# A change to a kernel

A Trainium2 kernel in Tile. Each change is traced through the code before it is run; then its result is given, and at the end why.

## The inputs

From the reference program:

~~~python
kernel_name = 'mk_adj_resnorm_d4_adj_128_b6d986'
~~~

The reference program's inputs, by name, type and shape:

~~~text
x: float32 [16, 1024, 128]
adj: float32 [16, 1024, 1024]
nodemask: bool [16, 1024]
L0_gnn_Wv: float32 [128, 128]
L0_gnn_bv: float32 [128]
L0_gnn_Wk: float32 [128, 128]
L0_gnn_bk: float32 [128]
L0_gnn_Wq: float32 [128, 128]
L0_gnn_bq: float32 [128]
L1_gnn_W: float32 [256, 128]
L1_gnn_b: float32 [128]
L2_gnn_W1: float32 [128, 256]
L2_gnn_b1: float32 [256]
L2_gnn_W2: float32 [256, 128]
L2_gnn_b2: float32 [128]
L2_gnn_eps: float32 [1]
L3_gnn_Wr1: float32 [128, 128]
L3_gnn_Wx1: float32 [128, 128]
L3_gnn_b1: float32 [128]
L3_gnn_g1: float32 [128]
L3_gnn_be1: float32 [128]
L3_gnn_Wr2: float32 [128, 128]
L3_gnn_Wx2: float32 [128, 128]
L3_gnn_b2: float32 [128]
L3_gnn_g2: float32 [128]
L3_gnn_be2: float32 [128]
L3_gnn_Wr3: float32 [128, 128]
L3_gnn_Wx3: float32 [128, 128]
L3_gnn_b3: float32 [128]
L3_gnn_g3: float32 [128]
L3_gnn_be3: float32 [128]
L3_gnn_Wl: float32 [384, 128]
L3_gnn_bl: float32 [128]
~~~

## The kernel

This version passes the check below.

~~~python
from contextlib import ExitStack
import numpy as np
import concourse.bass as bass
from concourse import mybir
from concourse._compat import with_exitstack
from concourse.masks import make_identity
F32 = mybir.dt.float32
F32R = mybir.dt.float32r
BF = mybir.dt.bfloat16
F8 = mybir.dt.float8e4
U8 = mybir.dt.uint8
AF = mybir.ActivationFunctionType
ALU = mybir.AluOpType
PSUM = bass.MemoryType.PSUM
DRAM = bass.MemoryType.DRAM
B, N, D, H2 = 16, 1024, 128, 256
P = 128
T = N // P
GS = 7
CH = 126
GC = CH // GS
NG = -(-N // GS)
TG = 21
R, G = 32, 4
K, Q = N // R, B // G
FAR = 2.0**16
LOWEST = -(2.0**100)
MAGIC = 2.0**23
CLAMP_HI = 90000000000000.0
PENALTY = 2.0**100
LN_EPS = 1e-5
def subset_tables():
    s = np.arange(P)
    lit = np.zeros((CH, GC, P), np.float32)
    for j in range(CH):
        lit[j, j // GS] = np.where((s >> (j % GS)) & 1, 1.0, -1.0)
    size = sum((s >> k) & 1 for k in range(GS))
    return lit, (1.0 - size).astype(np.float32).reshape(P, 1)
@with_exitstack
def tile_graph_layers(ctx: ExitStack, tc, a, out):
    nc = tc.nc
    x, adj, adjT = a["x"], a["adj"], a["adjT"]
    halves = (slice(0, 512), slice(512, 1024))
    consts = ctx.enter_context(tc.tile_pool(name="consts", bufs=1))
    dram = ctx.enter_context(tc.tile_pool(name="dram", bufs=1, space=DRAM))
    small = ctx.enter_context(tc.tile_pool(name="small", bufs=3))
    psum = ctx.enter_context(tc.tile_pool(name="psum", bufs=2, space=PSUM))
    def wide(name, tag="wide", bufs=2):
        return psum.tile([P, N], F32, tag=tag, name=name, bufs=bufs)
    def bank(name, dtype=F32):
        return psum.tile([P, 2048 // (2 if dtype == BF else 4)], dtype, tag="bank", name=name, bufs=2)
    ident = consts.tile([P, P], F32, name="ident")
    make_identity(nc, ident)
    ident_b = consts.tile([P, P], BF, name="ident_b")
    make_identity(nc, ident_b)
    penalty = consts.tile([P, P], BF, name="penalty")
    nc.vector.tensor_scalar_mul(penalty, ident, PENALTY)
    ones = consts.tile([P, P], F32, name="ones")
    nc.vector.memset(ones, 1.0)
    ones_b = consts.tile([P, P], BF, name="ones_b")
    nc.vector.memset(ones_b, 1.0)
    mhalf = consts.tile([P, T], F32, name="mhalf")
    nc.vector.memset(mhalf, -0.5)
    lit = consts.tile([CH, GC, P], F8, name="lit")
    nc.gpsimd.dma_start(out=lit, in_=a["lit"])
    one_less = consts.tile([P, 1], F32, name="one_less")
    nc.sync.dma_start(out=one_less, in_=a["one_less"])
    def weight(name, shape=(P, P), how=None, pool=consts):
        t = pool.tile(list(shape), F32, name="w_" + name)
        src = a[name] if how is None else a[name].rearrange(how[0], **how[1])
        nc.scalar.dma_start(out=t, in_=src)
        return t
    def column(name, n=1, pool=consts):
        return weight(name, (P, n), ("(c p) -> p c", {"p": P}), pool)
    def row(name, pool=consts):
        return weight(name, (1, P), ("(o f) -> o f", {"o": 1}), pool)
    WqT, WkT, WvT = (weight(f"L0_gnn_W{c}T") for c in "qkv")
    bq, bk, bv = column("L0_gnn_bq"), column("L0_gnn_bk"), row("L0_gnn_bv")
    W01 = weight("L1_gnn_W", (P, 2, P), ("(c p) o -> p c o", {"p": P}))
    b01 = column("L1_gnn_b")
    Wd = consts.tile([P, P], F32, name="Wd")
    nc.vector.tensor_sub(Wd, W01[:, 0, :], W01[:, 1, :])
    W1, b1 = weight("L2_gnn_W1", (P, H2)), column("L2_gnn_b1", 2)
    W2 = weight("L2_gnn_W2", (P, 2, P), ("(c p) o -> p c o", {"p": P}))
    b2 = row("L2_gnn_b2")
    eps1 = consts.tile([P, 1], F32, name="eps1")
    nc.scalar.dma_start(out=eps1, in_=a["L2_gnn_eps"].partition_broadcast(P))
    nc.vector.tensor_scalar_add(eps1, eps1, 1.0)
    half_mask = consts.tile([B, N], F32, name="half_mask")
    nc.gpsimd.dma_start(out=half_mask, in_=a["nodemask"])
    nm = consts.tile([P, T, B], F32, name="nm")
    pm = bank("pm")
    for t in range(T):
        nc.tensor.transpose(pm[:, t * B:(t + 1) * B], half_mask[:, t * P:(t + 1) * P], ident[:B, :B])
    nc.vector.tensor_copy(nm.rearrange("p t b -> p (t b)"), pm[:, :T * B])
    nc.vector.tensor_scalar(half_mask, half_mask, 0.5, None, op0=ALU.mult)
    half_rows = consts.tile([P, K, Q], F32, name="half_rows")
    for b in range(B):
        q, g = divmod(b, G)
        nc.gpsimd.dma_start(out=half_rows[g * R:(g + 1) * R, :, q],
                            in_=a["nodemask"][b].rearrange("(k r) -> r k", r=R))
    nc.vector.tensor_scalar(half_rows, half_rows, 0.5, None, op0=ALU.mult)
    of_graph = consts.tile([P, G], F32, name="of_graph")
    nc.vector.tensor_reduce(of_graph, ident.rearrange("p (g r) -> p g r", g=G), axis=mybir.AxisListType.X, op=ALU.add)
    above = consts.tile([P, Q, R], BF, name="above")
    nc.vector.memset(above, 1.0)
    running = consts.tile([P, Q, R], BF, name="running")
    nc.vector.memset(running, 1.0)
    nc.vector.memset(running[:, :, 0:1], 0.0)
    for g in range(G):
        nc.gpsimd.affine_select(out=above[g * R:(g + 1) * R], in_=above[g * R:(g + 1) * R], pattern=[[0, Q], [1, R]],
                                compare_op=ALU.is_gt, fill=0.0, base=0, channel_multiplier=-1)
    of_row = consts.tile([P, R], F32, name="of_row")
    nc.vector.tensor_reduce(of_row, ident.rearrange("p (g r) -> p r g", g=G), axis=mybir.AxisListType.X, op=ALU.add)
    X = {}
    x3 = [dram.tile([P, T, D], F32, name=f"x3_{b}") for b in range(B)]
    removed = dram.tile([K, P, Q, N], BF, name="removed")
    removed_T = dram.tile([K, P, Q, N], BF, name="removed_T")
    def transposed(dst, src):
        for h in range(2):
            p = bank("ptr")
            for t in range(4):
                nc.tensor.transpose(p[:, t * P:(t + 1) * P], src[:, 4 * h + t, :], ident)
            nc.scalar.copy(dst[:, halves[h]], p)
    def product(lhsT, rhs, name):
        p = wide(name)
        for s in halves:
            nc.tensor.matmul(p[:, s], lhsT, rhs[:, s], start=True, stop=True)
        return p
    def layernorm(dst, src):
        st = small.tile([P, T, 6], F32, name="ln_st")
        for t in range(T):
            nc.vector.bn_stats(out=st[:, t, :], in_=src[:, t, :])
        mv = small.tile([P, 4, T], F32, name="ln_mv")
        mean, apart, var, rs = (mv[:, i, :] for i in range(4))
        gp = nc.gpsimd
        gp.tensor_add(mean, st[:, :, 1], st[:, :, 4])
        gp.tensor_sub(apart, st[:, :, 1], st[:, :, 4])
        gp.tensor_scalar(mean, mean, -0.5, 0.0, op0=ALU.mult, op1=ALU.add)
        gp.tensor_mul(apart, apart, apart)
        gp.tensor_add(var, st[:, :, 2], st[:, :, 5])
        gp.tensor_scalar(var, var, 1.0 / D, LN_EPS, op0=ALU.mult, op1=ALU.add)
        gp.tensor_scalar(apart, apart, 0.25, 0.0, op0=ALU.mult, op1=ALU.add)
        gp.tensor_add(var, var, apart)
        gp.tensor_tensor(rs, var, mhalf, op=ALU.pow)
        gp.tensor_mul(mean, mean, rs)
        for t in range(T):
            gp.tensor_scalar(dst[:, t, :], src[:, t, :], rs[:, t:t + 1], mean[:, t:t + 1],
                             op0=ALU.mult, op1=ALU.add)
    def split(pool, src, left):
        parts = [pool.tile([P, T, D], BF, name=f"part{k}") for k in range(3)]
        for k in range(3):
            nc.scalar.copy(parts[k], left if k else src)
            if k < 2:
                nc.vector.tensor_sub(left, left if k else src, parts[k])
        return parts
    def aggregate(parts, m, name):
        p = wide(name)
        for s in halves:
            for c in range(T):
                for k in range(3):
                    nc.tensor.matmul(p[:, s], parts[k][:, c, :], m[:, c, s],
                                     start=(c == 0 and k == 0), stop=(c == T - 1 and k == 2))
        return p
    def layers_012():
        apool = es.enter_context(tc.tile_pool(name="apool", bufs=1))
        w4 = es.enter_context(tc.tile_pool(name="w4", bufs=1))
        dil = es.enter_context(tc.tile_pool(name="dil", bufs=1))
        w2 = es.enter_context(tc.tile_pool(name="w2", bufs=1))
        def attention(b, An):
            xT = w4.tile([P, N], F32, name="xT")
            transposed(xT, X[b])
            qT = w4.tile([P, N], F32, name="qT")
            kT = w4.tile([P, N], F32, name="kT")
            for w, bias, dst in ((WqT, bq, qT), (WkT, bk, kT)):
                nc.scalar.activation(dst, product(w, xT, "pqk"), AF.Relu, bias=bias)
            nc.gpsimd.tensor_scalar(kT, kT, -1.0, 0.0, op0=ALU.mult, op1=ALU.add)
            v = w4.tile([P, T, D], F32, name="v")
            pv = wide("pv").rearrange("p (t d) -> p t d", d=D)
            for t in range(T):
                nc.tensor.matmul(pv[:, t, :], xT[:, t * P:(t + 1) * P], WvT, start=True, stop=False)
                nc.tensor.matmul(pv[:, t, :], ones[0:1, :], bv, start=False, stop=True)
            nc.scalar.activation(v, pv, AF.Relu)
            yield
            y = w4.tile([P, T, D], F32, name="y")
            for t in range(T):
                off = w4.tile([P, N], BF, name="off", tag="pen")
                nc.scalar.activation(off, An[:, t, :], AF.Identity, bias=ones[:, 0:1], scale=-1.0)
                psc = wide("psc")
                for s in halves:
                    nc.tensor.matmul(psc[:, s], qT[:, t * P:(t + 1) * P], kT[:, s], start=True, stop=False)
                    nc.tensor.matmul(psc[:, s], penalty, off[:, s], start=False, stop=True)
                e = w4.tile([P, N], F32, name="e", bufs=2)
                top = small.tile([P, 1], F32, name="top")
                nc.vector.tensor_scalar(e, psc, -CLAMP_HI, None, op0=ALU.max, op1=ALU.min, accum_out=top)
                total = small.tile([P, 1], F32, name="total")
                nc.scalar.activation(e, e, AF.Exp, bias=top, scale=-1.0, accum_out=total)
                eT = w4.tile([P, T, P], F32, name="eT")
                for h in range(2):
                    p = bank("pe")
                    for c in range(4):
                        nc.tensor.transpose(p[:, c * P:(c + 1) * P],
                                            e[:, (4 * h + c) * P:(4 * h + c + 1) * P], ident)
                    nc.scalar.copy(eT[:, 4 * h:4 * h + 4, :].rearrange("p c i -> p (c i)"), p)
                pav = bank("pav")
                for c in range(T):
                    nc.tensor.matmul(pav[:, :D], eT[:, c, :], v[:, c, :], start=(c == 0), stop=(c == T - 1))
                share = small.tile([P, 1], F32, name="share")
                nc.vector.reciprocal(share, total)
                nc.vector.scalar_tensor_tensor(y[:, t, :], pav[:, :D], share, X[b][:, t, :],
                                               op0=ALU.mult, op1=ALU.add)
                yield
            layernorm(X[b], y)
        def project(b):
            xT = w4.tile([P, N], F32, name="xT1")
            transposed(xT, X[b])
            q = w4.tile([P, NG * GS], F32, name="q", bufs=2)
            nc.scalar.copy(q[:, :N], product(W01[:, 1, :], xT, "pq"))
            nc.vector.memset(q[:, N:], LOWEST)
            p = w4.tile([P, N], F32, name="p", bufs=2)
            nc.scalar.activation(p, product(Wd, xT, "pp"), AF.Identity, bias=b01)
            return q, p
        last = done = None
        def look_up(g, best, parts, hot):
            pg = wide("pg")
            for s in halves:
                for k, part in enumerate(parts):
                    nc.tensor.matmul(pg[:, s], part, hot[:, s], start=(k == 0), stop=(k == 1))
            if g == 0:
                return nc.vector.tensor_copy(best, pg).ins
            return nc.vector.tensor_max(best, best, pg).ins
        def max_conv(b, q, p, AT, between):
            nonlocal last, done
            qg = q.rearrange("o (g s) -> o g s", s=GS)
            best = w4.tile([P, N], F32, name="best", bufs=2)
            for g0 in range(0, NG, TG):
                sub = w2.tile([P, TG, P], F32, name="sub")
                nc.vector.memset(sub[:, :, 0:1], LOWEST)
                for k in range(GS):
                    n = 1 << k
                    nc.vector.tensor_max(sub[:, :, n:2 * n], sub[:, :, 0:n],
                                         qg[:, g0:g0 + TG, k:k + 1].to_broadcast([P, TG, n]))
                for g in range(g0, g0 + TG):
                    at = (g - g0) % 3
                    if at == 0:
                        pt = bank("pt")
                        for k in range(3):
                            nc.tensor.transpose(pt[:, k * P:(k + 1) * P], sub[:, g - g0 + k, :], ident)
                        high = w2.tile([P, 3 * P], F32R, name="high", bufs=2)
                        nc.scalar.copy(high, pt[:, :3 * P])
                        low = w2.tile([P, 3 * P], F32R, name="low", bufs=2)
                        nc.vector.tensor_sub(low, pt[:, :3 * P], high.bitcast(F32))
                    c, r = divmod(g, GC)
                    hot = w2.tile([P, N], F32R, name="hot", bufs=2)
                    for s in halves:
                        pm = psum.tile([P, 512], F32, tag="subset", name="pm", bufs=2)
                        nc.tensor.matmul(pm, lit[:, r, :], AT[c][:, s], start=True, stop=True)
                        nc.scalar.activation(hot[:, s], pm, AF.Relu, bias=one_less)
                    if last is not None:
                        done = look_up(*last)
                    last = g, best, [t[:, at * P:(at + 1) * P] for t in (high, low)], hot
                    between(g, done)
            return best
        def finish(b, best, p):
            nonlocal last
            if last is not None and last[1] is best:
                look_up(*last)
                last = None
            nc.vector.tensor_add(best, best, p)
            nc.scalar.activation(best, best, AF.Relu)
            y = w4.tile([P, T, D], F32, name="y1", tag="xT1")
            for h in range(2):
                pt = bank("ph")
                for t in range(4):
                    nc.tensor.transpose(pt[:, t * P:(t + 1) * P],
                                        best[:, (4 * h + t) * P:(4 * h + t + 1) * P], ident)
                nc.vector.tensor_add(y[:, 4 * h:4 * h + 4, :], X[b][:, 4 * h:4 * h + 4, :],
                                     pt.rearrange("p (t d) -> p t d", d=D))
            layernorm(X[b], y)
        def gin(b, An):
            xT = w4.tile([P, N], F32, name="xT")
            transposed(xT, X[b])
            parts = split(w2, X[b], w4.tile([P, T, D], F32, name="left", tag="e", bufs=2))
            yield
            pa = aggregate(parts, An, "pa")
            hT = w4.tile([P, N], F32, name="hT", tag="pen")
            nc.vector.scalar_tensor_tensor(hT, xT, eps1, pa, op0=ALU.mult, op1=ALU.add)
            yield
            zT = []
            for k, name in ((0, "qT"), (1, "kT")):
                z = w4.tile([P, N], F32, name=name)
                nc.scalar.activation(z, product(W1[:, k * P:(k + 1) * P], hT, "pz"), AF.Relu, bias=b1[:, k:k + 1])
                zT.append(z)
                yield
            py = wide("py").rearrange("p (t d) -> p t d", d=D)
            y = w4.tile([P, T, D], F32, name="y")
            for t in range(T):
                nc.tensor.matmul(py[:, t, :], ones[0:1, :], b2, start=True, stop=False)
                for k in range(2):
                    nc.tensor.matmul(py[:, t, :], zT[k][:, t * P:(t + 1) * P], W2[:, k, :],
                                     start=False, stop=(k == 1))
                nc.vector.scalar_tensor_tensor(y[:, t, :], py[:, t, :], nm[:, t, b:b + 1], X[b][:, t, :],
                                               op0=ALU.mult, op1=ALU.add)
            yield
            layernorm(X[b], y)
            nc.sync.dma_start(out=x3[b], in_=X[b])
        def dilation():
            adj_q = adj.rearrange("(q g) n m -> g n q m", g=G)
            axis = mybir.AxisListType.X
            hit = dil.tile([B, R, R], BF, name="hit")
            nc.gpsimd.memset(hit, 0.0)
            def load(k):
                own = slice(k * R, (k + 1) * R)
                E = dil.tile([P, Q, N], U8, name="E", bufs=2)
                for g in range(G):
                    nc.gpsimd.dma_start(out=E[g * R:(g + 1) * R], in_=adj_q[g, own])
                gone_T = None
                if k > 1:
                    gone_T = dil.tile([P, Q, N], BF, name="gone_T")
                    for q in range(Q):
                        nc.sync.dma_start(out=gone_T[:, q, :(k - 1) * R],
                                          in_=removed_T[k, :, q, :(k - 1) * R])
                counts = dil.tile([P, 5, Q], F32, name="counts", bufs=2)
                nc.gpsimd.memset(counts, 0.0)
                V = dil.tile([B, R, R], BF, name="V", bufs=2)
                return E, V, gone_T, counts
            def prepare(k, E, V, gone_T, counts):
                own = slice(k * R, (k + 1) * R)
                square = dil.tile([P, Q, R], BF, name="square")
                nc.vector.tensor_copy(square, E[:, :, own])
                square_T = dil.tile([P, Q, R], BF, name="square_T")
                nc.vector.transpose(square_T.rearrange("p q m -> p (q m)"), square.rearrange("p q m -> p (q m)"))
                upper = dil.tile([P, Q, R], BF, name="upper")
                nc.vector.tensor_mul(upper, square, above)
                nc.vector.tensor_reduce(counts[:, 3, :], square, axis=axis, op=ALU.add)
                yield
                U = dil.tile([P, Q, R], BF, name="U")
                nc.vector.tensor_tensor_scan(U.rearrange("p q m -> p (q m)"), running.rearrange("p q m -> p (q m)"),
                                             upper.rearrange("p q m -> p (q m)"), 0.0, op0=ALU.mult, op1=ALU.add)
                nc.vector.tensor_copy(counts[:, 4, :], U[:, :, R - 1])
                nc.vector.tensor_sub(counts[:, 3, :], counts[:, 3, :], counts[:, 4, :])
                nc.vector.tensor_mul(upper, upper, square_T)
                far = dil.tile([P, Q, R], F32, name="far")
                nc.vector.scalar_tensor_tensor(far, U, FAR, upper, op0=ALU.add, op1=ALU.mult)
                Vp = dil.tile([P, Q, R], BF, name="Vp")
                nc.vector.tensor_scalar(Vp, far, -1.0, FAR, op0=ALU.mult, op1=ALU.add)
                Vd = dram.tile([B, R, R], BF, name=f"above{k}")
                for g in range(G):
                    nc.sync.dma_start(out=Vd.rearrange("(q g) n m -> g n q m", g=G)[g], in_=Vp[g * R:(g + 1) * R])
                nc.sync.dma_start(out=V, in_=Vd)
                yield
                for q in range(Q):
                    if k > 1:
                        nc.vector.scalar_tensor_tensor(
                            E[:, q, :(k - 1) * R], E[:, q, :(k - 1) * R], 1.0, gone_T[:, q, :(k - 1) * R],
                            op0=ALU.mult, op1=ALU.is_gt, accum_out=counts[:, 0, q:q + 1])
                    if k < K - 1:
                        junk = dil.tile([P, N], U8, name="junk")
                        nc.scalar.activation(junk[:, :N - (k + 1) * R], E[:, q, (k + 1) * R:], AF.Copy,
                                             accum_out=counts[:, 1, q:q + 1])
                    yield
            now, last_T = load(0), None
            for _ in prepare(0, *now):
                pass
            for k in range(K):
                E, V, _, counts = now
                own = slice(k * R, (k + 1) * R)
                if k:
                    prev = slice((k - 1) * R, k * R)
                    nc.vector.tensor_tensor(E[:, :, prev], E[:, :, prev], last_T[:, :, 0, :], op=ALU.is_gt)
                    nc.vector.tensor_reduce(counts[:, 2, :], E[:, :, prev], axis=axis, op=ALU.add)
                spread = dil.tile([P, 5, Q, G], F32, name="spread")
                nc.vector.tensor_mul(spread, counts.unsqueeze(3).to_broadcast([P, 5, Q, G]),
                                     of_graph.unsqueeze(1).unsqueeze(1).to_broadcast([P, 5, Q, G]))
                p = bank("pc")
                for c, slots in enumerate(((0, 2, 3), (1, 4))):
                    for i in slots:
                        nc.tensor.matmul(p[:B, c * R:(c + 1) * R], spread[:, i].rearrange("p q g -> p (q g)"), of_row,
                                         start=(i == slots[0]), stop=(i == slots[-1]))
                yield 1
                low = dil.tile([B, R], F32, name="low_counts")
                nc.vector.tensor_copy(low, p[:B, 0:R])
                rest = dil.tile([B, R], F32, name="rest")
                nc.vector.scalar_tensor_tensor(rest, p[:B, R:2 * R], 0.5, half_mask[:, own], op0=ALU.add, op1=ALU.mult)
                if k + 1 < K:
                    following = load(k + 1)
                    ahead = prepare(k + 1, *following)
                yield 1
                gp = nc.gpsimd
                for n in range(R - 1):
                    if n % 4 == 3 and k + 1 < K:
                        next(ahead, None)
                    m = slice(k * R + n, k * R + n + 1)
                    mine = low[:, n:n + 1]
                    sc = small.tile([B, 6], F32, name="sc")
                    half, sf, none, at, to = (sc[:, i:i + 1] for i in range(5))
                    gp.tensor_scalar(half, mine, half_mask[:, m], rest[:, n:n + 1], op0=ALU.mult, op1=ALU.add)
                    gp.tensor_scalar(sf, half, MAGIC, -MAGIC, op0=ALU.add, op1=ALU.add)
                    gp.tensor_scalar(sf, half, 5.5, sf, op0=ALU.is_gt, op1=ALU.mult)
                    gp.tensor_scalar(none, half, 1.0, FAR, op0=ALU.is_le, op1=ALU.mult)
                    gp.tensor_sub(at, mine, sf)
                    gp.tensor_scalar(to, at, sf, none, op0=ALU.subtract, op1=ALU.subtract)
                    last = small.tile([B, R], F32, name="last_rank")
                    gp.tensor_scalar(hit[:, n, n + 1:], V[:, n, n + 1:], at, None, op0=ALU.is_equal)
                    gp.tensor_scalar(last[:, n + 1:], V[:, n, n + 1:], to, None, op0=ALU.is_le)
                    gp.tensor_add(hit[:, n, n + 1:], hit[:, n, n + 1:], last[:, n + 1:])
                    gp.tensor_sub(low[:, n + 1:], low[:, n + 1:], hit[:, n, n + 1:])
                    yield 1.6
                hit_d = dram.tile([B, R, R], BF, name=f"hit{k}")
                nc.sync.dma_start(out=hit_d, in_=hit)
                hit_p = dil.tile([P, Q, R], BF, name="hit_p")
                for g in range(G):
                    nc.sync.dma_start(out=hit_p[g * R:(g + 1) * R],
                                      in_=hit_d.rearrange("(q g) n m -> g n q m", g=G)[g])
                yield B * NG / K - 61.1
                hit_T = dil.tile([P, Q, R], BF, name="hit_T")
                nc.vector.transpose(hit_T.rearrange("p q m -> p (q m)"), hit_p.rearrange("p q m -> p (q m)"))
                nc.vector.tensor_tensor(E[:, :, own], E[:, :, own], hit_T, op=ALU.is_gt)
                nc.vector.tensor_reduce(counts[:, 3, :], E[:, :, own], axis=axis, op=ALU.add)
                num = dil.tile([P, Q], F32, name="num")
                nc.vector.tensor_reduce(num, counts[:, 0:4, :].rearrange("p s q -> p q s"), axis=axis, op=ALU.add)
                yield 1
                half = dil.tile([P, Q], F32, name="half")
                nc.vector.scalar_tensor_tensor(half, num, 0.5, half_rows[:, k, :], op0=ALU.add, op1=ALU.mult)
                sf = dil.tile([P, Q], F32, name="sf")
                nc.vector.tensor_scalar(sf, half, MAGIC, -MAGIC, op0=ALU.add, op1=ALU.add)
                scale = dil.tile([P, Q], F32, name="scale")
                nc.vector.tensor_scalar(scale, half, 5.5, None, op0=ALU.is_gt)
                nc.vector.tensor_mul(sf, sf, scale)
                centre = dil.tile([P, Q], F32, name="centre")
                nc.vector.tensor_scalar_mul(centre, sf, -1.5)
                width = dil.tile([P, Q], F32, name="width")
                nc.vector.tensor_scalar(width, half, 1.0, -1.0, op0=ALU.is_gt, op1=ALU.add)
                nc.vector.scalar_tensor_tensor(width, sf, 0.5, width, op0=ALU.mult, op1=ALU.add)
                after = K - 1 - k
                if after:
                    last_T = dil.tile([P, Q, after, R], BF, name="last_T")
                yield 1
                ranks = [None] * Q
                for q in range(Q + 1):
                    if q < Q:
                        rank = ranks[q] = dil.tile([P, N], F32, name="rank", bufs=2)
                        nc.vector.tensor_tensor_scan(rank, E[:, q, :], E[:, q, :], 0.0, op0=ALU.add, op1=ALU.max)
                        nc.scalar.activation(rank, rank, AF.Abs, bias=centre[:, q:q + 1], scale=scale[:, q:q + 1])
                    if q:
                        gone = dil.tile([P, N], BF, name="gone", bufs=2)
                        nc.vector.scalar_tensor_tensor(gone, ranks[q - 1], width[:, q - 1:q], E[:, q - 1, :],
                                                       op0=ALU.is_equal, op1=ALU.mult)
                        nc.sync.dma_start(out=removed[k, :, q - 1, :], in_=gone)
                        if after:
                            nc.vector.transpose(last_T[:, q - 1].rearrange("p k r -> p (k r)"),
                                                gone[:, (k + 1) * R:])
                            if after > 1:
                                nc.sync.dma_start(out=removed_T[k + 2:, :, q - 1, own].rearrange("k p r -> p k r"),
                                                  in_=last_T[:, q - 1, 1:, :])
                    yield 1.5
                if after:
                    now = following
        def load_x(b):
            X[b] = apool.tile([P, T, D], F32, name="X", bufs=3)
            nc.sync.dma_start(out=X[b], in_=x[b].rearrange("(t p) d -> p t d", p=P))
        def load_rows(b):
            An = apool.tile([P, T, N], F8, name="An", bufs=2)
            nc.gpsimd.dma_start(out=An, in_=adj[b].rearrange("(t p) m -> p t m", p=P))
            return An
        def load_columns(b):
            AT = []
            for c in range(T + 1):
                rows = min(CH, N - c * CH)
                t = apool.tile([CH, N], F8, name="AT", bufs=2 * T + 2)
                if rows < CH:
                    nc.gpsimd.memset(t, 0.0)
                nc.gpsimd.dma_start(out=t[:rows], in_=adjT[b, c * CH:c * CH + rows])
                AT.append(t)
            return AT
        dilate = dilation()
        due = 0.0
        def behind(ins, start):
            for i in nc.cur_bb.bb.instructions[start:]:
                tc.add_manual_dep(i, ins.name, mybir.DependencyInfo(
                    mybir.DependencyClass.NoSync, mybir.DependencyReason.SCHED_ONLY), reason="pace")
        def others(b):
            if b:
                finish(b - 1, *ended[b - 1])
                yield 3
                for _ in gin(b - 1, An.pop(b - 1)):
                    yield 3
            if b + 1 < B:
                load_x(b + 1)
                An[b + 1] = load_rows(b + 1)
                AT[b + 1] = load_columns(b + 1)
                yield 6
                for _ in attention(b + 1, An[b + 1]):
                    yield 9
                qp[b + 1] = project(b + 1)
            yield NG
        load_x(0)
        An, AT, qp, ended = {0: load_rows(0)}, {0: load_columns(0)}, {}, {}
        for _ in attention(0, An[0]):
            pass
        qp[0] = project(0)
        for b in range(B):
            rest, turn = others(b), 0
            def between(g, ins):
                nonlocal due, turn
                while due <= b * NG + g:
                    start = len(nc.cur_bb.bb.instructions)
                    due += next(dilate, B * NG)
                    if ins is not None:
                        behind(ins, start)
                while turn <= g:
                    turn += next(rest)
            q, p = qp.pop(b)
            ended[b] = max_conv(b, q, p, AT.pop(b), between), p
            for _ in rest:
                pass
        finish(B - 1, *ended[B - 1])
        for rest in (gin(B - 1, An[B - 1]), dilate):
            for _ in rest:
                pass
    with ExitStack() as es:
        layers_012()
    xpool = ctx.enter_context(tc.tile_pool(name="xpool", bufs=1))
    sb = ctx.enter_context(tc.tile_pool(name="sb", bufs=1))
    kept = [dram.tile([P, T, N], F8, name=f"kept{b}") for b in range(B)]
    around = [dram.tile([P, N], F32, name=f"around{b}") for b in range(B)]
    hidden = [[dram.tile([P, N], F32, name=f"hidden{l}_{b}") for b in range(B)] for l in range(2)]
    degree = [dram.tile([N], F32, name=f"degree{b}") for b in range(B)]
    share = [dram.tile([N], F32, name=f"share{b}") for b in range(B)]
    there = [dram.tile([N], BF, name=f"there{b}") for b in range(B)]
    Wr, Wx, bs, gs, bes = ([f(f"L3_gnn_{w}{l}", pool=xpool) for l in (1, 2, 3)] for w, f in (
        ("Wr", weight), ("Wx", weight), ("b", column), ("g", column), ("be", column)))
    Wl = weight("L3_gnn_Wl", (P, 3, P), ("(c p) o -> p c o", {"p": P}), xpool)
    bl = column("L3_gnn_bl", pool=xpool)
    R3 = [xpool.tile([P, N], F32, name=f"r{b}") for b in range(B)]
    def rows_bank(name):
        return psum.tile([P, 4, D], F32, tag="subset", name=name, bufs=2)
    def load_edges(b):
        gone = sb.tile([P, T, N], F8, name="gone_all")
        q, g = divmod(b, G)
        rows = removed[:, g * R:(g + 1) * R, q, :].rearrange("(c k) r i -> k r c i", c=T)
        for k in range(P // R):
            nc.gpsimd.dma_start(out=gone[k * R:(k + 1) * R], in_=rows[k])
        near = sb.tile([P, T, N], F8, name="near", bufs=2)
        nc.gpsimd.dma_start(out=near, in_=adjT[b].rearrange("(c p) i -> p c i", p=P))
        return gone, near
    def edges(b):
        gone, near = load_edges(b)
        for c in range(T):
            for h, s in enumerate(halves):
                p = bank("pgone")
                nc.tensor.matmul(p, ident_b, gone[:, c, s], start=True, stop=False)
                for t in range(4):
                    nc.tensor.matmul(p[:, t * P:(t + 1) * P], gone[:, 4 * h + t, c * P:(c + 1) * P], ident_b,
                                     start=False, stop=(t == 3))
                nc.vector.tensor_tensor(near[:, c, s], near[:, c, s], p, op=ALU.is_gt, saturate=False)
        nc.sync.dma_start(out=kept[b], in_=near)
        deg = sb.tile([1, N], F32, name="deg", tag="sq", bufs=2)
        for s in halves:
            p = bank("pdeg")
            for c in range(T):
                nc.tensor.matmul(p, ones_b, near[:, c, s], start=(c == 0), stop=(c == T - 1))
            nc.scalar.copy(deg[:, s], p[0:1, :])
        nc.sync.dma_start(out=degree[b], in_=deg)
        d = sb.tile([T, P], F32, name="deg_t")
        nc.sync.dma_start(out=d, in_=degree[b].rearrange("(t i) -> t i", t=T))
        z = sb.tile([T, P], BF, name="there_t")
        nc.vector.tensor_scalar_min(z, d, 1.0)
        nc.sync.dma_start(out=there[b].rearrange("(t i) -> t i", t=T), in_=z)
        nc.vector.tensor_scalar_max(d, d, 1.0)
        nc.vector.reciprocal(d, d)
        nc.sync.dma_start(out=share[b].rearrange("(t i) -> t i", t=T), in_=d)
        return near
    def load_share(b):
        part = sb.tile([P, N], F32, name="share")
        nc.sync.dma_start(out=part, in_=share[b].partition_broadcast(P))
        return part
    def expanded(near):
        m = []
        for c in range(T):
            m.append(sb.tile([P, N], F32R, name="m", bufs=10))
            nc.scalar.copy(m[c], near[:, c, :])
        return m
    def convolve(src, m, part):
        high = sb.tile([P, T, D], F32R, name="high3")
        nc.scalar.copy(high, src)
        low = sb.tile([P, T, D], F32R, name="low3")
        nc.vector.tensor_sub(low, src, high.bitcast(F32))
        pa = wide("pagg")
        for c in range(T):
            for k, piece in enumerate((high, low)):
                for s in halves:
                    nc.tensor.matmul(pa[:, s], piece[:, c, :], m[c][:, s],
                                     start=(c == 0 and k == 0), stop=(c == T - 1 and k == 1))
        u = sb.tile([P, N], F32, name="u")
        nc.vector.tensor_mul(u, pa, part)
        return u
    def sage(b, u, h, z, weights):
        wr, wx, bias, extra = weights
        po = wide("po")
        for s in halves:
            nc.tensor.matmul(po[:, s], wx, h[:, s], start=True, stop=False)
            if extra is not None:
                nc.tensor.matmul(po[:, s], extra, z[:, s], start=False, stop=False)
            nc.tensor.matmul(po[:, s], wr, u[:, s], start=False, stop=True)
        o = sb.tile([P, N], F32, name="o", tag="sq", bufs=2)
        nc.scalar.activation(o, po, AF.Identity, bias=bias)
        r = sb.tile([P, T, D], F32, name="r_rows", bufs=2)
        n = small.tile([P, T], F32, name="length")
        rows = []
        for h in range(2):
            p = rows_bank("rows")
            for t in range(4):
                nc.tensor.transpose(p[:, t, :], o[:, (4 * h + t) * P:(4 * h + t + 1) * P], ident)
            sq = sb.tile([P, 4, D], F32, name="sq_rows", bufs=2)
            nc.scalar.activation(sq, p, AF.Square)
            nc.vector.tensor_reduce(n[:, 4 * h:4 * h + 4], sq, axis=mybir.AxisListType.X, op=ALU.add)
            rows.append(p)
        nc.vector.tensor_scalar_max(n, n, 1e-24)
        nc.gpsimd.tensor_tensor(n, n, mhalf, op=ALU.pow)
        nc.gpsimd.tensor_mul(n, n, nm[:, :, b])
        for h in range(2):
            q = slice(4 * h, 4 * h + 4)
            nc.vector.scalar_tensor_tensor(r[:, q, :], rows[h], 0.0, n[:, q].unsqueeze(2).to_broadcast([P, 4, D]),
                                           op0=ALU.max, op1=ALU.mult)
        return r
    def columns(b, r, stats):
        for h in range(2):
            p = bank("phid")
            for t in range(4):
                nc.tensor.transpose(p[:, t * P:(t + 1) * P], r[:, 4 * h + t, :], ident)
            nc.scalar.copy(R3[b][:, halves[h]], p)
            nc.vector.bn_stats(out=stats[:, 2 * b + h, :], in_=p)
    def in_rows(p):
        left = sb.tile([3, P], F32, name="left3")
        nc.vector.tensor_copy(left, p[:3, :P])
        e = sb.tile([3, P], BF, name="extra", bufs=2)
        nc.vector.memset(e, 0.0)
        for i in range(3):
            part = sb.tile([3, P], BF, name="part3")
            nc.vector.tensor_copy(part, left)
            if i < 2:
                nc.vector.tensor_sub(left, left, part)
            nc.vector.scalar_tensor_tensor(e, part, ident[:3, i:i + 1], e, op0=ALU.mult, op1=ALU.add)
        return e
    scaled = [None] * 3
    pl = xpool.tile([P, 1], F32, name="out_bias")
    nc.vector.tensor_copy(pl, bl)
    def batchnorm(l, stats):
        mv = sb.tile([P, 2], F32, name="mv")
        nc.vector.bn_aggr(out=mv, in_=stats.rearrange("p c s -> p (c s)"))
        st = sb.tile([P, 2], F32, name="st")
        scale, shift = st[:, 0:1], st[:, 1:2]
        nc.gpsimd.tensor_scalar(scale, mv[:, 1:2], 1e-5, None, op0=ALU.add)
        nc.gpsimd.tensor_tensor(scale, scale, mhalf[:, 0:1], op=ALU.pow)
        nc.vector.tensor_mul(scale, scale, gs[l])
        nc.vector.tensor_mul(shift, mv[:, 0:1], scale)
        nc.vector.tensor_sub(shift, bes[l], shift)
        scaled[l] = xpool.tile([P, P], F32, name=f"Wl_s{l}")
        wr = wx = bias = extra = None
        if l < 2:
            wr = sb.tile([P, P], F32, name="Wr_s", bufs=2)
            nc.vector.tensor_scalar_mul(wr, Wr[l + 1], scale)
            wx = sb.tile([P, P], F32, name="Wx_s", bufs=2)
            nc.vector.tensor_scalar_mul(wx, Wx[l + 1], scale)
            p = bank("pshift")
            nc.tensor.matmul(p[:, 0:1], Wx[l + 1], shift, start=True, stop=True)
            bias = sb.tile([P, 1], F32, name="bias_s", bufs=2)
            nc.vector.tensor_add(bias, bs[l + 1], p[:, 0:1])
            shifts = sb.tile([P, P], F32, name="shifts")
            nc.vector.tensor_scalar_mul(shifts, ones, shift)
            p = bank("pshift")
            nc.tensor.matmul(p[:, :P], shifts, Wr[l + 1], start=True, stop=True)
            extra = in_rows(p)
        nc.vector.tensor_scalar_mul(scaled[l], Wl[:, l, :], scale)
        p = bank("pshift")
        nc.tensor.matmul(p[:, 0:1], Wl[:, l, :], shift, start=True, stop=True)
        nc.vector.tensor_add(pl, pl, p[:, 0:1])
        return wr, wx, bias, extra
    def pass_on(b, l, r, m, part, stats):
        columns(b, r, stats)
        nc.sync.dma_start(out=hidden[l][b], in_=R3[b])
        nc.sync.dma_start(out=around[b], in_=convolve(r, m, part))
    stats = sb.tile([P, 2 * B, 6], F32, name="stats", bufs=2)
    weights = Wr[0], Wx[0], bs[0], None
    near = {b: edges(b) for b in range(2)}
    for b in range(B):
        x0 = sb.tile([P, T, D], F32, name="h", bufs=2)
        nc.sync.dma_start(out=x0, in_=x3[b])
        part = load_share(b)
        m = expanded(near.pop(b))
        transposed(R3[b], x0)
        r = sage(b, convolve(x0, m, part), R3[b], None, weights)
        pass_on(b, 0, r, m, part, stats)
        if b + 2 < B:
            near[b + 2] = edges(b + 2)
    def second(b):
        u = sb.tile([P, N], F32, name="h", bufs=2)
        nc.sync.dma_start(out=u, in_=around[b])
        z = sb.tile([3, N], BF, name="there", bufs=2)
        nc.sync.dma_start(out=z, in_=there[b].partition_broadcast(3))
        return sage(b, u, R3[b], z, weights)
    weights = batchnorm(0, stats)
    stats = sb.tile([P, 2 * B, 6], F32, name="stats", bufs=2)
    r = second(0)
    for b in range(B):
        near = sb.tile([P, T, N], F8, name="near", bufs=2)
        nc.sync.dma_start(out=near, in_=kept[b])
        part = load_share(b)
        following = second(b + 1) if b + 1 < B else None
        pass_on(b, 1, r, expanded(near), part, stats)
        r = following
    weights = batchnorm(1, stats)
    stats = sb.tile([P, 2 * B, 6], F32, name="stats", bufs=2)
    r = second(0)
    for b in range(B):
        following = second(b + 1) if b + 1 < B else None
        columns(b, r, stats)
        r = following
    batchnorm(2, stats)
    def summed(b):
        hs = []
        for l in range(2):
            r = sb.tile([P, N], F32, name=("high3", "m")[l], bufs=(1, 10)[l])
            nc.sync.dma_start(out=r, in_=hidden[l][b])
            hs.append(r)
        p = wide("pl")
        for s in halves:
            for l, r in enumerate((*hs, R3[b])):
                nc.tensor.matmul(p[:, s], scaled[l], r[:, s], start=(l == 0), stop=(l == 2))
        o = sb.tile([P, N], F32, name="o", tag="sq", bufs=2)
        nc.scalar.activation(o, p, AF.Identity, bias=pl)
        return o
    o = summed(0)
    for b in range(B):
        following = summed(b + 1) if b + 1 < B else None
        xb = sb.tile([P, T, D], F32, name="h", bufs=2)
        nc.sync.dma_start(out=xb, in_=x3[b])
        for h in range(2):
            p = rows_bank("pback")
            for t in range(4):
                nc.tensor.transpose(p[:, t, :], o[:, (4 * h + t) * P:(4 * h + t + 1) * P], ident)
            for t in range(4):
                nc.vector.scalar_tensor_tensor(xb[:, 4 * h + t, :], p[:, t, :], nm[:, 4 * h + t, b:b + 1],
                                               xb[:, 4 * h + t, :], op0=ALU.mult, op1=ALU.add)
        layernorm(xb, xb)
        nc.sync.dma_start(out=out[b].rearrange("(t p) d -> p t d", p=P), in_=xb)
        o = following
def kernel(**inputs):
    import concourse.bacc as _bacc
    import concourse.tile as _tile
    from concourse.bass_utils import run_bass_kernel_spmd as _run
    given = {n: np.asarray(v) for n, v in inputs.items()}
    given["adjT"] = given["adj"].transpose(0, 2, 1)
    for c in "qkv":
        given[f"L0_gnn_W{c}T"] = given.pop(f"L0_gnn_W{c}").T
    given["lit"], given["one_less"] = subset_tables()
    nc = _bacc.Bacc("TRN2", target_bir_lowering=False, num_devices=1)
    arrays, aps = {}, {}
    for name, v in given.items():
        v = np.ascontiguousarray(v)
        arrays[f"in_{name}_dram"] = v
        aps[name] = nc.dram_tensor(f"in_{name}_dram", v.shape, mybir.dt.from_np(v.dtype), kind="ExternalInput").ap()
    out = nc.dram_tensor("out_0_dram", (B, N, D), F32, kind="ExternalOutput").ap()
    with _tile.TileContext(nc) as tc:
        tile_graph_layers(tc, aps, out)
    r = _run(nc, [arrays], core_ids=[0])
    return r.results[0]["out_0_dram"]
~~~

## The check

Each version is built for the chip and then run in the instruction-level simulator with its race detector on. The run must end, and the outputs must be finite and agree with the reference within bounds. A version can fail by a data race, a semaphore race, a deadlock, NaN or inf, wrong values, a read of memory that it has not written, or a refusal by the build. The simulator fills memory that was never written with NaN and refuses most reads of bytes that still belong to an earlier tile. Tile gives a tile its slot at its first write; tiles of one tag take their slots in the order in which the code first writes them, while other ready work may be reordered; a deadlock over slots is found when the kernel is built.

## Change 1, to the kernel above

~~~diff
--- before.py
+++ after.py
@@ -17,9 +17,9 @@
 P = 128
 T = N // P
 GS = 7
-CH = 126
-GC = CH // GS
 NG = -(-N // GS)
+CG = 16
+NC = -(-NG // CG)
 TG = 21
 R, G = 32, 4
 K, Q = N // R, B // G
@@ -31,11 +31,18 @@
 LN_EPS = 1e-5
 def subset_tables():
     s = np.arange(P)
-    lit = np.zeros((CH, GC, P), np.float32)
-    for j in range(CH):
-        lit[j, j // GS] = np.where((s >> (j % GS)) & 1, 1.0, -1.0)
+    lit = np.zeros((4, 32, 4, P), np.float32)
+    for k in range(GS):
+        for r in range(4):
+            lit[:, GS * r + k, r] = np.where((s >> k) & 1, 1.0, -1.0)
     size = sum((s >> k) & 1 for k in range(GS))
-    return lit, (1.0 - size).astype(np.float32).reshape(P, 1)
+    return lit.reshape(P, 4, P), (1.0 - size).astype(np.float32).reshape(P, 1)
+def in_groups(adjT):
+    cols = np.zeros((B, NC * CG * GS, N), adjT.dtype)
+    cols[:, :N] = adjT
+    g = np.zeros((B, NC, 4, 32, N), adjT.dtype)
+    g[:, :, :, :4 * GS] = cols.reshape(B, NC, 4, 4, GS, N).transpose(0, 1, 3, 2, 4, 5).reshape(B, NC, 4, 4 * GS, N)
+    return g.reshape(B, NC, P, N)
 @with_exitstack
 def tile_graph_layers(ctx: ExitStack, tc, a, out):
     nc = tc.nc
@@ -48,7 +55,9 @@
     def wide(name, tag="wide", bufs=2):
         return psum.tile([P, N], F32, tag=tag, name=name, bufs=bufs)
     def bank(name, dtype=F32):
-        return psum.tile([P, 2048 // (2 if dtype == BF else 4)], dtype, tag="bank", name=name, bufs=2)
+        return psum.tile([P, 2048 // (2 if dtype == BF else 4)], dtype, tag="bank", name=name, bufs=4)
+    def single(name):
+        return bank(name)
     ident = consts.tile([P, P], F32, name="ident")
     make_identity(nc, ident)
     ident_b = consts.tile([P, P], BF, name="ident_b")
@@ -61,7 +70,7 @@
     nc.vector.memset(ones_b, 1.0)
     mhalf = consts.tile([P, T], F32, name="mhalf")
     nc.vector.memset(mhalf, -0.5)
-    lit = consts.tile([CH, GC, P], F8, name="lit")
+    lit = consts.tile([P, 4, P], BF, name="lit")
     nc.gpsimd.dma_start(out=lit, in_=a["lit"])
     one_less = consts.tile([P, 1], F32, name="one_less")
     nc.sync.dma_start(out=one_less, in_=a["one_less"])
@@ -86,6 +95,24 @@
     eps1 = consts.tile([P, 1], F32, name="eps1")
     nc.scalar.dma_start(out=eps1, in_=a["L2_gnn_eps"].partition_broadcast(P))
     nc.vector.tensor_scalar_add(eps1, eps1, 1.0)
+    def in_three(v, name):
+        p = bank("p3")
+        nc.tensor.matmul(p[:, :P], ones[0:1, :], v, start=True, stop=True)
+        left = setup.tile([3, P], F32, name="left_b")
+        nc.vector.tensor_copy(left, p[:3, :P])
+        e = consts.tile([3, 4, P], BF, name=name)
+        nc.vector.memset(e, 0.0)
+        for i in range(3):
+            part = setup.tile([3, P], BF, name="part_b")
+            nc.vector.tensor_copy(part, left)
+            if i < 2:
+                nc.vector.tensor_sub(left, left, part)
+            nc.vector.scalar_tensor_tensor(e[:, 0, :], part, ident[:3, i:i + 1], e[:, 0, :], op0=ALU.mult, op1=ALU.add)
+        for i in range(1, 4):
+            nc.vector.tensor_copy(e[:, i, :], e[:, 0, :])
+        return e
+    with tc.tile_pool(name="setup", bufs=2) as setup:
+        bv3, b23 = in_three(bv, "bv3"), in_three(b2, "b23")
     half_mask = consts.tile([B, N], F32, name="half_mask")
     nc.gpsimd.dma_start(out=half_mask, in_=a["nodemask"])
     nm = consts.tile([P, T, B], F32, name="nm")
@@ -178,8 +205,9 @@
             v = w4.tile([P, T, D], F32, name="v")
             pv = wide("pv").rearrange("p (t d) -> p t d", d=D)
             for t in range(T):
-                nc.tensor.matmul(pv[:, t, :], xT[:, t * P:(t + 1) * P], WvT, start=True, stop=False)
-                nc.tensor.matmul(pv[:, t, :], ones[0:1, :], bv, start=False, stop=True)
+                if t % 4 == 0:
+                    nc.tensor.matmul(pv[:, t:t + 4, :], ones_b[:3, :], bv3, start=True, stop=False)
+                nc.tensor.matmul(pv[:, t, :], xT[:, t * P:(t + 1) * P], WvT, start=False, stop=(t % 4 == 3))
             nc.scalar.activation(v, pv, AF.Relu)
             yield
             y = w4.tile([P, T, D], F32, name="y")
@@ -250,12 +278,21 @@
                         nc.scalar.copy(high, pt[:, :3 * P])
                         low = w2.tile([P, 3 * P], F32R, name="low", bufs=2)
                         nc.vector.tensor_sub(low, pt[:, :3 * P], high.bitcast(F32))
-                    c, r = divmod(g, GC)
-                    hot = w2.tile([P, N], F32R, name="hot", bufs=2)
-                    for s in halves:
-                        pm = psum.tile([P, 512], F32, tag="subset", name="pm", bufs=2)
-                        nc.tensor.matmul(pm, lit[:, r, :], AT[c][:, s], start=True, stop=True)
-                        nc.scalar.activation(hot[:, s], pm, AF.Relu, bias=one_less)
+                    if g % CG == 0:
+                        load_columns(b * NC + g // CG + 2)
+                    if g % 2 == 0:
+                        two = range(g, min(g + 2, NG))
+                        hots = [w2.tile([P, N], F32R, name="hot", bufs=4) for _ in two]
+                        for s in halves:
+                            pms = []
+                            for e in two:
+                                c, r = divmod(e, CG)
+                                r, own = r // 4, slice(e % 4 * 32, e % 4 * 32 + 32)
+                                pms.append(single("pm"))
+                                nc.tensor.matmul(pms[-1], lit[own, r, :], AT[b * NC + c][own, s], start=True, stop=True)
+                            for pm, hot in zip(pms, hots):
+                                nc.scalar.activation(hot[:, s], pm, AF.Relu, bias=one_less)
+                    hot = hots[g % 2]
                     if last is not None:
                         done = look_up(*last)
                     last = g, best, [t[:, at * P:(at + 1) * P] for t in (high, low)], hot
@@ -295,12 +332,15 @@
             py = wide("py").rearrange("p (t d) -> p t d", d=D)
             y = w4.tile([P, T, D], F32, name="y")
             for t in range(T):
-                nc.tensor.matmul(py[:, t, :], ones[0:1, :], b2, start=True, stop=False)
+                if t % 4 == 0:
+                    nc.tensor.matmul(py[:, t:t + 4, :], ones_b[:3, :], b23, start=True, stop=False)
                 for k in range(2):
                     nc.tensor.matmul(py[:, t, :], zT[k][:, t * P:(t + 1) * P], W2[:, k, :],
-                                     start=False, stop=(k == 1))
-                nc.vector.scalar_tensor_tensor(y[:, t, :], py[:, t, :], nm[:, t, b:b + 1], X[b][:, t, :],
-                                               op0=ALU.mult, op1=ALU.add)
+                                     start=False, stop=(t % 4 == 3 and k == 1))
+                if t % 4 == 3:
+                    q = slice(t - 3, t + 1)
+                    nc.vector.tensor_mul(y[:, q, :], py[:, q, :], nm[:, q, b].unsqueeze(2).to_broadcast([P, 4, D]))
+                    nc.vector.tensor_add(y[:, q, :], y[:, q, :], X[b][:, q, :])
             yield
             layernorm(X[b], y)
             nc.sync.dma_start(out=x3[b], in_=X[b])
@@ -463,16 +503,10 @@
             An = apool.tile([P, T, N], F8, name="An", bufs=2)
             nc.gpsimd.dma_start(out=An, in_=adj[b].rearrange("(t p) m -> p t m", p=P))
             return An
-        def load_columns(b):
-            AT = []
-            for c in range(T + 1):
-                rows = min(CH, N - c * CH)
-                t = apool.tile([CH, N], F8, name="AT", bufs=2 * T + 2)
-                if rows < CH:
-                    nc.gpsimd.memset(t, 0.0)
-                nc.gpsimd.dma_start(out=t[:rows], in_=adjT[b, c * CH:c * CH + rows])
-                AT.append(t)
-            return AT
+        def load_columns(at):
+            if at < B * NC:
+                AT[at] = apool.tile([P, N], BF, name="AT", bufs=4)
+                nc.gpsimd.dma_start(out=AT[at], in_=a["adjG"][at // NC, at % NC])
         dilate = dilation()
         due = 0.0
         def behind(ins, start):
@@ -488,14 +522,15 @@
             if b + 1 < B:
                 load_x(b + 1)
                 An[b + 1] = load_rows(b + 1)
-                AT[b + 1] = load_columns(b + 1)
                 yield 6
                 for _ in attention(b + 1, An[b + 1]):
                     yield 9
                 qp[b + 1] = project(b + 1)
             yield NG
         load_x(0)
-        An, AT, qp, ended = {0: load_rows(0)}, {0: load_columns(0)}, {}, {}
+        An, AT, qp, ended = {0: load_rows(0)}, {}, {}, {}
+        for at in range(2):
+            load_columns(at)
         for _ in attention(0, An[0]):
             pass
         qp[0] = project(0)
@@ -511,7 +546,7 @@
                 while turn <= g:
                     turn += next(rest)
             q, p = qp.pop(b)
-            ended[b] = max_conv(b, q, p, AT.pop(b), between), p
+            ended[b] = max_conv(b, q, p, AT, between), p
             for _ in rest:
                 pass
         finish(B - 1, *ended[B - 1])
@@ -534,7 +569,7 @@
     bl = column("L3_gnn_bl", pool=xpool)
     R3 = [xpool.tile([P, N], F32, name=f"r{b}") for b in range(B)]
     def rows_bank(name):
-        return psum.tile([P, 4, D], F32, tag="subset", name=name, bufs=2)
+        return psum.tile([P, 4, D], F32, tag="bank", name=name, bufs=4)
     def load_edges(b):
         gone = sb.tile([P, T, N], F8, name="gone_all")
         q, g = divmod(b, G)
@@ -754,6 +789,7 @@
     given["adjT"] = given["adj"].transpose(0, 2, 1)
     for c in "qkv":
         given[f"L0_gnn_W{c}T"] = given.pop(f"L0_gnn_W{c}").T
+    given["adjG"] = in_groups(given["adjT"])
     given["lit"], given["one_less"] = subset_tables()
     nc = _bacc.Bacc("TRN2", target_bir_lowering=False, num_devices=1)
     arrays, aps = {}, {}
~~~

### Trace

1. Hunks in order.
 - Constants: `CH`, `GC` go; `CG = 16`, `NC = -(-147//16) = 10`.
 - Host: `subset_tables` gives lit as (128, 4, 128). `in_groups` builds `adjG` as (16, 10, 128, 1024).
 - PSUM: tag "bank" goes from 2 to 4 buffers; `single` is an alias for `bank`.
 - `lit` tile becomes [128,4,128] BF.
 - `in_three` with pool `setup` makes `bv3`, `b23`, each [3,4,128] BF.
 - Attention: one bias matmul per four `t`, then `WvT` matmuls with start=False.
 - `max_conv`: chunk loads in the loop, groups in pairs, K=32 matmuls, `hot` bufs=4, `pm` in tag "bank".
 - `gin`: one bias matmul per bank, evacuation by four `t`.
 - `load_columns(at)`: AT [128,1024] BF, bufs=4; its callers change.
 - `rows_bank` moves to tag "bank".
 - `kernel` adds `adjG`.

2. Leftover names. `CH` and `GC` were used in `subset_tables`, the `lit` tile, `divmod(g, GC)` and the old `load_columns`; all four are replaced. `load_columns` and `AT` are locals of `layers_012`, bound before `max_conv` first runs. `setup` is bound by the `with` before `in_three` is called. `adjT` is still fed and is read by `load_edges`.

3. Do the lit and adjG layouts agree? Columns pad to 10·112 = 1120. The reshape (NC, 4, 4, 7) reads group r of a chunk as (a, b) = (r//4, r%4). After the transpose, feature k sits on partition 32b + 7a + k. `lit[:, GS * r + k, r]` puts the sign row at 7a+k in slot a, for every b. The matmul takes `lit[own, r // 4, :]` with `own` from e%4, and e%4 = r%4 because 16 is a multiple of 4.
 Group 0: partitions 0-6, slot 0. Group 73: c=4, r=9, own 32:64, slot 2, rows 46-52 = 32+14+k. Group 146: c=9, r=2, own 64:96, slot 0. It covers features 1022..1028; the last five are padding zeros.
 Rows of other groups in the same 32 meet zeros of slot a, and rows 28-31 are zero on both sides. The sum is exact small integers in BF. The layout agrees.

4. Is each chunk written before its read? 0 and 1 are loaded up front. At b=0, g=0 loads 2, g=16 loads 3, and so on; g=128 loads 10, g=144 loads 11. At b=1, g=0 loads 12. At b=15, g=128 asks for 160, which fails `at < B * NC`. Each chunk is loaded once, two ahead of its use. Loading j+2 takes the slot of j-2, whose matmuls are all earlier in the code. A pair starts at an even g and so never crosses a multiple of 16. The tile is fully written, 128 by 1024. The load converts dtype if needed and is on gpsimd, which the Trainium skill requires of a casting DMA.

5. Pairing. `two = range(g, min(g + 2, NG))`: g=0 gives 0,1; g=20 gives 20,21, although `sub` changes at 21, which does not matter because `hot` reads lit, AT and the constant `one_less`, not `sub`. g=146 gives one, and `hots[146 % 2]` is `hots[0]`. The next graph starts even with fresh `hots`.
 Slots of `hot`: when g, g+1 are written, g-1 is still pending in `last`. The four latest are g-2..g+1, and the lookups of g-4 and g-3 have been issued. At the graph boundary the new 0 and 1 take the slots of 144 and 145; lookup 145 was issued in iteration 146. No slot is awaited by its own later reader.

6. K=32 matmuls. Start partitions 0, 32, 64, 96 are legal row tiles by the Trainium skill's tensor page, and both operands start at the same partition. Do two row tiles write one bank at once? `pms.append(single("pm"))` gives each matmul a full 2 KiB tile; both of a pair are live until their Relu. A slot is reused only after that ScalarE read. So no bank is shared.

7. PSUM total: wide 2×2 banks + bank 4 = 8 banks. The old total was 4+2+2 = 8. No tag "subset" remains.

8. Does merging pm into "bank" make a slot cycle? Walk the code order for live tiles. `pc` from dilation is held over a `yield 1` until `low` and `rest` read it: 1 slot. `pt` is read by high and low at once. A pair of pm is 2. `ptr`, `pe`, `pav`, `ph` are read before their generator yields. The peak in code order is about 3 of 4. Suppose the scheduler has a pm waiting on the slot of `pc`. The reader `low` carries the pace edge to `done`, the lookup of an earlier g, whose `hot` came from earlier pm tiles. No edge points to the waiting pm, so the reader can proceed. In `sage`, two `rows` tiles live until the final multiply and nothing of tag "bank" is requested between. No cycle.

9. Bias in V. `matmul(pv[:, t:t + 4, :], ones_b[:3, :], bv3, start=True)` covers columns 0-511, bank 0 of `pv`; t=4 covers bank 1. It sets has_written over the whole bank, and the four `WvT` matmuls add. 512 moving columns is the limit, met exactly. `start=True` occurs once per bank, so it clears no partial sum. The final stop lies on one quarter only; last_mm has no effect on hardware by the Trainium skill's PSUM page, and the `pgone` group in `edges` has the same shape of group.

10. Is `bv3` right? `p` rows 0-2 hold bv; `part` takes BF roundings of the rest, and `ident[:3, i:i+1]` puts part i on row i. Three 8-bit pieces carry 24 bits. `e` is cleared first, then slot 0 is copied to slots 1-3. Both SBUF tensor inputs start at partition 0. `left` and `part` are written before every read.

11. `gin`: `b23` opens each bank, and the eight W2 matmuls add with start=False. After t=3 and t=7, y = py·nm + X. `tensor_mul` has one PSUM input and an SBUF broadcast [P,4,D] from `nm[:, q, b]`. The formula is the old one. `X[b]` is overwritten only by the later layernorm.

12. Space. Layers 0-2: AT 18432→8192, hot 8192→16384, lit 2304→1024, bv3 and b23 +2048; net −1280.
 Last phase, per partition with 32-byte padding:
 - consts 17024 (includes lit 1024, bv3/b23 2048, half_mask 4096)
 - small 608·3 = 1824
 - xpool 72032 (R3 65536)
 - sb 120960 (m 40960, near 16384, gone 8192, sq 8192, r_rows 8192, h 8192, the rest 30848)

 The sum is 211840 against about 208 KiB (about 212,800), which leaves about 1,000 bytes. Growth here is 768. `setup` (1536 bytes) would not fit beside this, but its `with` closes long before `sb` opens. It fits, narrowly.

13. Weighing. Indices, layouts, slots and banks all close. The riskiest new access is the pair of K=32 matmuls in different row tiles; separate tiles from `pms.append(single("pm"))` close it. What remains is the margin of about 1,000 bytes and the builder's handling of row tile 96. A pass is forecast.

Verdict before the run: it passes the check (chance of passing: 84 in 100).

### Result

The version passed the check.

## Why change 1 passed

A near version deadlocked:

~~~text
DeadlockException: Deadlock detected!
Tile bias3_141 (needed by I-142, InstMemset from kernel.py::104) is waiting for a slot of tag 'bias3' (without tag= or offset=, a tile's tag is its name) of pool 'consts' (bufs=1); all of that tag's slots are held by bias3_121.
Tile X_9038 (needed by I-9039, InstDMACopy from kernel.py::498) is waiting for a slot of tag 'X' (without tag= or offset=, a tile's tag is its name) of pool 'apool' (bufs=3); all of that tag's slots are held by X_232, X_5096, X_708.
[cut]
~~~

From that version to this one (the hunks that bear on the fault; 2 others are left out):

~~~diff
--- before.py
+++ after.py
@@ -96,13 +96,13 @@
     nc.scalar.dma_start(out=eps1, in_=a["L2_gnn_eps"].partition_broadcast(P))
     nc.vector.tensor_scalar_add(eps1, eps1, 1.0)
-    def in_three(v):
+    def in_three(v, name):
         p = bank("p3")
         nc.tensor.matmul(p[:, :P], ones[0:1, :], v, start=True, stop=True)
-        left = consts.tile([3, P], F32, name="left_b")
+        left = setup.tile([3, P], F32, name="left_b")
         nc.vector.tensor_copy(left, p[:3, :P])
-        e = consts.tile([3, 4, P], BF, name="bias3")
+        e = consts.tile([3, 4, P], BF, name=name)
         nc.vector.memset(e, 0.0)
         for i in range(3):
-            part = consts.tile([3, P], BF, name="part_b")
+            part = setup.tile([3, P], BF, name="part_b")
             nc.vector.tensor_copy(part, left)
             if i < 2:
@@ -112,5 +112,6 @@
             nc.vector.tensor_copy(e[:, i, :], e[:, 0, :])
         return e
-    bv3, b23 = in_three(bv), in_three(b2)
+    with tc.tile_pool(name="setup", bufs=2) as setup:
+        bv3, b23 = in_three(bv, "bv3"), in_three(b2, "b23")
     half_mask = consts.tile([B, N], F32, name="half_mask")
     nc.gpsimd.dma_start(out=half_mask, in_=a["nodemask"])
~~~

The easiest place to break is the pair of bias tiles that must live together. `bv3` is read by attention's `ones_b[:3, :], bv3` matmul for every graph up to 15, and `b23` by `gin` for every graph. Both come from `consts`, which has `bufs=1`. By the language's rule, stated again in the message, a tile without `tag=` or `offset=` takes its name as its tag. This version passes `name=name` with "bv3" and "b23", so each tile has its own tag and slot.

The near version gave both the name "bias3". Its message shows `bias3_141`, wanted by I-142, the InstMemset, waiting while `bias3_121` holds the only slot. That slot frees only after the last attention. The message also shows X_9038 waiting while `X_232`, `X_708` and `X_5096` hold the three slots of `X`. The code closes the ring: attention of graph 3 needs the fourth X. Likely that waits for graph 0's X, which `gin(0)` still reads, and `gin(0)` needs `b23`. The two waits are printed; the links between them are read from the code.

`left_b` and `part_b` are scratch, read out before their successors need a slot, so the `setup` pool with `bufs=2` serves them. The build found the deadlock, so no program of the near version existed.

On a chip. No chip run of this version is shown, and a pass in the simulator leaves that open.

The trace in hindsight. The forecast was right. Step 13 decided it, resting on steps 3 to 12, but no step asked which tags `bv3` and `b23` take in `consts`. Step 10 checked their values and start partitions, and step 12 counted 2048 bytes for the two without asking what gives each its own slot, so the deciding line was passed over.

Step 5 is false in "the new 0 and 1 take the slots of 144 and 145". With four buffers and 147 `hot` tiles per graph, taken in turn, they take those of 143 and 144. Both lookups had been issued, so its conclusion stands.

The sums of step 12 recount to 211840 bytes with about 1,000 left, and the result settles that the kernel fits. It also settles the "bank" slots of step 8, since a deadlock over slots is found at the build, and, for the build and the simulator only, the row tile at 96.

To carry over. When a helper that allocates from a `bufs=1` pool is called more than once and returns its tile, follow how long the first one is still read; where the returned tiles must live together, check that each has a slot of its own, for instance by its own name or tag.
